# A change to a kernel

A Trainium2 kernel in raw Bass. Each change is traced through the code before it is run; then its result is given, and at the end why.

## The inputs

From the reference program:

~~~python
kernel_name = 'mk_gnn_preln_d1_gnn_r8_5a63aa'
_drawn_inputs = setup_inputs
def setup_inputs(seed: int=0):
    np.random.seed(seed)
    _w = jnp.asarray
    def _rec_inputs():
        import jax
        import jax.numpy as jnp
        _gk = jax.random.key(seed)
        x = -0.000202 + 1 * jax.random.normal(jax.random.fold_in(_gk, 1), (6250, 128), jnp.float32)
        src = jax.random.randint(jax.random.fold_in(_gk, 2), (100000,), 0, 6250, jnp.int32)
        dst = jax.random.randint(jax.random.fold_in(_gk, 3), (100000,), 0, 6250, jnp.int32)
        _o = jnp.argsort(dst, stable=True)
        src = src[_o]
        dst = dst[_o]
        edge_attr_128 = -8.16379e-05 + 0.999858 * jax.random.normal(jax.random.fold_in(_gk, 12), (100000, 128), jnp.float32)
        return (x, src, dst, edge_attr_128)
    x, src, dst, edge_attr_128 = _rec_inputs()
    def _L0_gnn_setup():
        import jax, jax.numpy as jnp
        import numpy as np
        N_NODES = 6250
        N_EDGES = 100000
        D = 128
        RRELU_SLOPE = (1.0 / 8.0 + 1.0 / 3.0) / 2.0
        def _layer(h, edge_feats, src, dst, deg, iso, Wn, Ws, Wi, num_nodes):
            msg = (h[src] + edge_feats) @ Wn.T
            agg = jax.ops.segment_sum(msg, dst, num_segments=num_nodes)
            agg = agg / jnp.maximum(deg, 1.0)[:, None]
            self_msg = jnp.where(iso[:, None], h @ Wi.T, h @ Ws.T)
            x = agg + self_msg
            return jnp.where(x >= 0, x, RRELU_SLOPE * x)
        key = jax.random.key(seed)
        ks = jax.random.split(key, 10)
        s = 1.0 / np.sqrt(D)
        return {'node_feats': jax.random.normal(ks[0], (N_NODES, D), dtype=jnp.float32), 'edge_feats': jax.random.normal(ks[1], (N_EDGES, D), dtype=jnp.float32), 'src': jax.random.randint(ks[2], (N_EDGES,), 0, N_NODES, dtype=jnp.int32), 'dst': jax.random.randint(ks[3], (N_EDGES,), 0, N_NODES, dtype=jnp.int32), 'Wn0': jax.random.uniform(ks[4], (D, D), jnp.float32, -s, s), 'Ws0': jax.random.uniform(ks[5], (D, D), jnp.float32, -s, s), 'Wi0': jax.random.uniform(ks[6], (D, D), jnp.float32, -s, s), 'Wn1': jax.random.uniform(ks[7], (D, D), jnp.float32, -s, s), 'Ws1': jax.random.uniform(ks[8], (D, D), jnp.float32, -s, s), 'Wi1': jax.random.uniform(ks[9], (D, D), jnp.float32, -s, s)}
    _L0_gnn_all = _L0_gnn_setup()
    _L0_gnn_in = {k: v for k, v in _L0_gnn_all.items() if k in ('Wn0', 'Ws0', 'Wi0', 'Wn1', 'Ws1', 'Wi1')}
    del _L0_gnn_all
    return {'x': x, 'src': src, 'dst': dst, 'edge_attr_128': edge_attr_128, 'L0_gnn_Wn0': _L0_gnn_in['Wn0'], 'L0_gnn_Ws0': _L0_gnn_in['Ws0'], 'L0_gnn_Wi0': _L0_gnn_in['Wi0'], 'L0_gnn_Wn1': _L0_gnn_in['Wn1'], 'L0_gnn_Ws1': _L0_gnn_in['Ws1'], 'L0_gnn_Wi1': _L0_gnn_in['Wi1']}
def setup_inputs(seed=0):
    import zlib
    import numpy as np
    out = dict(_drawn_inputs(seed))
    spreads = {}
    factors = {}
    for name, (base, spread) in spreads.items():
        noise = np.random.default_rng([zlib.crc32(name.encode()), seed]).standard_normal(out[name].shape)
        drawn = base * np.exp(spread * noise) if base else spread * noise
        out[name] = jnp.asarray(drawn.astype(out[name].dtype))
    for name, factor in factors.items():
        out[name] = (out[name] * factor).astype(out[name].dtype)
    return out
~~~

## The kernel

This version passes the check below. Parts that the changes do not touch are left out, as marked.

~~~python
import concourse.bass as bass
from concourse import mybir
from contextlib import ExitStack
def gnn_program(nc, x, src, dst, edge_attr, Wn0, Ws0, Wi0, Wn1, Ws1, Wi1, out):
    fp32 = mybir.dt.float32
    bf16 = mybir.dt.bfloat16
    i32 = mybir.dt.int32
    i16 = mybir.dt.int16
    ALU = mybir.AluOpType
    ACT = mybir.ActivationFunctionType
    AX = mybir.AxisListType
    ds = bass.ds
# ... lines 13 to 19 stand in the diff
    WINDOWS = -(-COLS // W)
    TABLE = WINDOWS * W
    TAIL_N = NODES - (BLOCKS - 1) * BLOCK
    NB = 5
    STEPS = BLOCKS // NB
    TILES = 2 * BLOCKS
    UNITS = 16
    CHUNKS = 14
    UNIT = P * CHUNKS
    SPAN = 4
    ALL_CHUNKS = UNITS * CHUNKS
    HALF = ALL_CHUNKS // 2
    CW = 14
    CODES = TILES * CW
    COUNTED = UNITS * UNIT
    SLOTS = 16
    QUADS = 4
    QS = SLOTS // QUADS
    GROUP = P * SLOTS
    FULL = (EDGES - COUNTED) // GROUP
    GROUPS = FULL + 1
    TAIL_P = (EDGES - COUNTED - FULL * GROUP) // SLOTS
# ... lines 42 to 44 left out
    BUILT0 = ALL_CHUNKS
    BUILT = ROUNDS * SLOTS
# ... lines 47 to 53 left out
    assert COUNTED + FULL * GROUP + TAIL_P * SLOTS == EDGES and 0 < TAIL_P <= P
    assert GROUPS == 3 + 4 * ROUNDS and FIRST_B + 2 * ROUNDS - 2 == BLOCKS - 3 and AT_END[4] == AT_END[3] + 1
    assert UNITS // 2 * CHUNKS == HALF and BLOCKS % NB == 0 and TAIL_N % 2 == 0
    G0, G1 = COUNTED, COUNTED + FULL * GROUP
    edge_full = edge_attr[G0:G1, :].rearrange("(g p k) d -> p g (k d)", p=P, k=SLOTS)
    edge_tail = edge_attr[G1:EDGES, :].rearrange("(p k) d -> p (k d)", k=SLOTS)
    edge_unit = edge_attr[0:COUNTED, :].rearrange("(u p k) d -> p u (k d)", p=P, k=CHUNKS)
    x_full = x[0:(BLOCKS - 1) * BLOCK, :].rearrange("(b p j) d -> p b (j d)", p=P, j=2)
    x_tail = x[(BLOCKS - 1) * BLOCK:NODES, :].rearrange("(p j) d -> p (j d)", j=2)
    out_full = out[0:(BLOCKS - 1) * BLOCK, :].rearrange("(b p j) d -> p b (j d)", p=P, j=2)
    out_tail = out[(BLOCKS - 1) * BLOCK:NODES, :].rearrange("(p j) d -> p (j d)", j=2)
    ctx = ExitStack()
    with ctx:
        def sb(name, shape, dt=fp32):
            return ctx.enter_context(nc.sbuf_tensor(name, shape, dt))
        def pb(name, shape):
            return ctx.enter_context(nc.psum_tensor(name, shape, fp32))
        def sem(name):
# ... lines 72 to 78 stand in the diff
        gath = sb("gath", [P, SLOTS, D])
        edge = sb("edge", [P, SLOTS, D])
        hot = sb("hot", [P, SLOTS, W])
        src_sb = sb("src_sb", [P, GROUPS, SLOTS], i32)
        dst_sb = sb("dst_sb", [P, GROUPS, SLOTS])
        idx = sb("idx", [P, SLOTS], i32)
        iota = sb("iota", [P, W])
        ones = sb("ones", [P, P])
# ... lines 87 to 101 stand in the diff
        iota_lane = sb("iota_lane", [P, P], bf16)
        iota_code = sb("iota_code", [P, CODES], i16)
        lane_hot = sb("lane_hot", [P, 2, P], bf16)
        code_hot = sb("code_hot", [P, 2, CODES], bf16)
        base_i = sb("base_i", [1, GROUPS + UNITS], i32)
        mixed_i = sb("mixed_i", [1, 1], i32)
        row_in = sb("row_in", [P, 2, D])
        mean = sb("mean", [P, BLOCK])
        h_lone = sb("h_lone", [P, BLOCK])
        h_met = sb("h_met", [P, BLOCK])
        made = sb("made", [P, BLOCK])
# ... lines 113 to 115 left out
        in_u_hot = u_hot[:, :, :].rearrange("p k w -> p (k w)")
        in_u_edge = u_edge[:, 2:CHUNKS, :].rearrange("p k d -> p (k d)")
        def nth(buffer, i, count=1):
            return buffer[:, i * BLOCK:(i + count) * BLOCK]
# ... lines 120 to 123 left out
        with ExitStack() as setup:
            def setup_sb(name, shape, dt=fp32):
                return setup.enter_context(nc.sbuf_tensor(name, shape, dt))
            dst_i = setup_sb("dst_i", [P, GROUPS, SLOTS], i32)
            w_raw = setup_sb("w_raw", [P, 6, D])
            u_dst_i = setup_sb("u_dst_i", [P, UNITS, CHUNKS], i32)
# ... lines 130 to 136 left out
            c_row = setup_sb("c_row", [1, 2, ALL_CHUNKS])
            c_bad = setup_sb("c_bad", [1, 4, ALL_CHUNKS])
# ... lines 139 to 145 left out
            b_row = setup_sb("b_row", [1, 2, BUILT])
            b_bad = setup_sb("b_bad", [1, 4, BUILT])
# ... lines 148 to 162 left out
        h_parts = sb("h_parts", [P, 3, TILES, D], bf16)
# ... lines 164 to 168 left out
        p_unit = pb("p_unit", [P, 512])
        p_prod = pb("p_prod", [P, 512])
# ... lines 171 to 213 left out
        s_added = sem("s_added")
        u_rows = sem("u_rows")
        u_hots = sem("u_hots")
        u_win = sem("u_win")
        u_win_added = sem("u_win_added")
        u_lane = sem("u_lane")
        u_code = sem("u_code")
        u_gap = sem("u_gap")
        u_cnt = sem("u_cnt")
        u_cnt_added = sem("u_cnt_added")
        u_zero = sem("u_zero")
        u_stored = sem("u_stored")
        u_count = [sem(f"u_count{h}") for h in range(2)]
        u_prod = sem("u_prod")
        u_prod_added = sem("u_prod_added")
        x_idx = sem("x_idx")
        x_gath = [sem(f"x_gath{kind}") for kind in range(2)]
        x_edge = [sem(f"x_edge{kind}") for kind in range(2)]
        x_moved = sem("x_moved")
        x_hot = sem("x_hot")
        x_win = sem("x_win")
        x_added = sem("x_added")
# ... lines 236 to 249 left out
        def general(engine):
            engine.wait_ge(s_base, 1)
            return engine.value_load(mixed_i[0:1, 0:1], min_val=0, max_val=1)
        def blocks_of(j, first):
            if first == 0:
                return [(FIRST_B, 0, 2)]
            if first is not None and first < LAG:
# ... lines 257 to 284 left out
        def _(sp):
# ... lines 286 to 311 left out
            def load_edges(q, g, n):
                at = slice(q * QS * D, (q + 1) * QS * D)
                to = edge[:, q * QS:(q + 1) * QS, :].rearrange("p k d -> p (k d)")
                sp.wait_ge(s_used, QUADS * n + (q + 1))
                if g is None:
                    sp.dma_start(to[0:TAIL_P, :], edge_tail[:, at]).then_inc(s_edge[q], 16)
                else:
                    sp.dma_start(to, edge_full[:, ds(g, 1), at].rearrange("p g n -> p (g n)")).then_inc(s_edge[q], 16)
            def store_block(layer, b, i, last=False):
# ... lines 321 to 328 left out
                else:
                    sp.dma_start(h_rows[1][:, ds(b, 1), :].rearrange("p b n -> p (b n)"),
                                 x_sb[:, ds(b, 1), :].rearrange("p b n -> p (b n)")).then_inc(n_store, 16)
                if layer:
                    sp.wait_ge(n_store, 16 * m + 16)
            def unit_rows(u):
                sp.wait_ge(u_win, u + 1)
                sp.dma_start(u_edge[:, :, :].rearrange("p k d -> p (k d)"),
                             edge_unit[:, ds(u, 1), :].rearrange("p u n -> p (u n)")).then_inc(u_rows, 16)
            def counts_of(half):
                return count[:, half, :, :].rearrange("p t w -> p (t w)")
            def store_counts(u, half):
                sp.wait_ge(u_cnt_added, CHUNKS * u + (CHUNKS + 1))
# ... lines 342 to 348 left out
            def end_loads(layer):
# ... lines 350 to 354 left out
                if layer:
                    for i in range(len(AT_END)):
                        to = end_x[:, 2 * i:2 * i + 2, :].rearrange("p k d -> p (k d)")
                        if AT_END[i] == BLOCKS - 1:
                            sp.dma_start(to[0:TAIL_N // 2, :], x_tail).then_inc(n_end_rows, 16)
                        else:
                            sp.dma_start(to, x_full[:, AT_END[i], :]).then_inc(n_end_rows, 16)
# ... lines 362 to 438 left out
            with sp.If(mixed_sp != 0):
# ... lines 440 to 446 left out
                with sp.Fori(0, FULL) as g:
                    sp.wait_ge(x_win, g * (WINDOWS - 1) + 1)
                    sp.dma_start(whole, edge_full[:, ds(g, 1), :].rearrange("p g n -> p (g n)")).then_inc(x_edge[0], 16)
# ... lines 450 to 465 left out
        def _(pool):
# ... lines 467 to 483 left out
            pool.affine_select(out=ident[:, :], in_=ident[:, :], compare_op=ALU.not_equal, fill=1.0,
                               base=0, pattern=[[-1, P]], channel_multiplier=1).then_inc(s_ident, 1)
# ... lines 486 to 489 left out
            pool.memset(count[:, 0, :, :], 0.0).then_inc(s_zeroed, 1)
# ... lines 491 to 505 left out
            for layer in range(2):
# ... lines 507 to 515 left out
                with pool.If(mixed_pool != 0):
                    for kind, (items, slots, _) in enumerate(KINDS):
                        with pool.Fori(0, items) as g:
                            pool.wait_ge(x_idx, g + (layer * (GROUPS + UNITS) + kind * GROUPS + 1))
# ... lines 520 to 523 left out
        def _(act):
# ... lines 525 to 542 left out
            for c in range(STEPS):
# ... lines 544 to 546 left out
                for t in range(2 * NB * c, 2 * NB * (c + 1)):
                    row = x_sb[:, t // 2, (t % 2) * D:(t % 2 + 1) * D]
                    ins = act.activation(row, row, ACT.Relu, bias=shift[:, t:t + 1], scale=rstd[:, t:t + 1])
                ins.then_inc(s_norm, 1)
# ... lines 551 to 555 left out
            def product_out(m, node=p_node, to=made[:, :]):
                act.wait_ge(n_prod, m + 1)
                act.activation(to, node, ACT.Copy).then_inc(n_made, 1)
            def part_of_h(layer, part, c):
                if part:
                    act.wait_ge(s_rest[part - 1], layer * STEPS + c + 1)
                act.activation(h_parts[:, part, 2 * NB * c:2 * NB * (c + 1), :].rearrange("p t d -> p (t d)"),
                               x_sb[:, NB * c:NB * (c + 1), :].rearrange("p b n -> p (b n)"),
                               ACT.Copy).then_inc(s_part[part], 1)
            def code_hots(c, half):
                act.wait_ge(u_cnt, c + 1)
                act.activation(code_hot[:, half, :], iota_code[:, :], ACT.Abs, bias=code[:, ds(c, 1)]).then_inc(u_gap, 1)
# ... lines 568 to 598 left out
            for layer in range(2):
# ... lines 600 to 639 left out
                with act.If(mixed_act != 0):
# ... lines 641 to 644 left out
                    for kind, (items, slots, w0) in enumerate(KINDS):
                        table = (src_sb, u_src)[kind]
                        with act.Fori(0, items) as g:
                            act.wait_ge(x_win, g * (WINDOWS - w0) + (x_start(layer, kind) + 1))
# ... lines 649 to 653 left out
        def _(dve):
            chain = [0]
            def link(ins):
                chain[0] += 1
                ins.then_inc(s_chain, 1)
                dve.wait_ge(s_chain, chain[0])
# ... lines 660 to 664 left out
            def moments(c):
                dve.wait_ge(s_x[c], 32 if c == STEPS - 1 else 16)
                for t in range(2 * NB * c, 2 * NB * (c + 1)):
                    ins = dve.bn_stats(stats[:, t, :], x_sb[:, t // 2, (t % 2) * D:(t % 2 + 1) * D])
                link(ins)
                for t in range(2 * NB * c, 2 * NB * (c + 1)):
                    ins = dve.bn_aggr(mv[:, t, :], stats[:, t, :])
                ins.then_inc(s_mv, 1)
# ... lines 673 to 683 left out
            link(dve.tensor_reduce(ends_part[:, 1, :], dst_sb[:, :, :], AX.X, ALU.max))
            link(dve.tensor_scalar(dst_sb[:, FULL, :], dst_sb[:, FULL, :], 0.0, float(2 * TABLE), ALU.is_lt, ALU.mult))
            link(dve.tensor_tensor(dst_sb[:, FULL, :], dst_sb[:, FULL, :], dst_i[:, FULL, :], ALU.add))
            dve.tensor_reduce(ends_part[:, 0, :], dst_sb[:, :, :], AX.X, ALU.min).then_inc(s_ends_part, 1)
            dve.wait_ge(s_chk, 32)
            link(dve.tensor_copy(u_dst[:, :, :], u_dst_i[:, :, :]))
            built = [t[:, :].unsqueeze(1) for t in (b_src, b_dst, b_tmp, b_tile, b_lane_f, b_code_f)]
            counted = [t[:, :, :] for t in (c_src, c_dst, c_tmp, c_tile, c_lane_f, c_code_f)]
            dve.wait_ge(s_chk_b, 2 * 16 * ROUNDS)
            for (_, c_d, _, _, _, code_f), least, most in ((counted, c_ends[:, 0, :], c_ends[:, 1, :]),
                                                          (built, b_ends[:, 0:1], b_ends[:, 1:2])):
                link(dve.tensor_copy(code_f, c_d))
                link(dve.tensor_reduce(least, code_f, AX.X, ALU.min))
                dve.tensor_reduce(most, code_f, AX.X, ALU.max).then_inc(s_chk_part, 1)
            for (c_s, _, tmp, tile, lane_f, code_f), least in ((counted, c_ends[:, 0, :]), (built, b_ends[:, 0:1])):
                rows_, parts_ = c_s.shape[0], c_s.shape[1]
                link(dve.tensor_scalar(tmp, c_s, 1, 127, ALU.arith_shift_right, ALU.bitwise_and))
                dve.tensor_copy(lane_f, tmp)
                link(dve.tensor_scalar(tile, c_s, 8, 1, ALU.arith_shift_right, ALU.logical_shift_left))
                link(dve.tensor_scalar(tmp, c_s, 1, None, ALU.bitwise_and))
                dve.tensor_tensor(code_f, least.unsqueeze(2).broadcast_to([rows_, parts_, P]), code_f, ALU.subtract)
                link(dve.tensor_tensor(tile, tile, tmp, ALU.add))
                dve.scalar_tensor_tensor(code_f, tile, float(-CW), code_f, ALU.mult, ALU.add).then_inc(s_chk_part, 1)
# ... lines 707 to 709 left out
            dve.wait_ge(s_ends, 1)
            link(dve.tensor_copy(ends[:, :, :], p_blk[0:1, 0:2 * GROUPS].rearrange("o (i g) -> o i g", i=2)))
            dve.wait_ge(s_chk_row, 1)
            link(dve.tensor_copy(c_row[:, :, :], p_unit[0:1, 0:2 * ALL_CHUNKS].rearrange("o (i c) -> o i c", i=2)))
            link(dve.tensor_copy(b_row[:, :, :], p_main[0:1, 0, 0:2 * BUILT].rearrange("o (i c) -> o i c", i=2)))
            dve.wait_ge(s_iota, 1)
            least, most = c_row[:, 0, :], c_row[:, 1, :]
            unit_least = least.rearrange("o (u c) -> o u c", c=CHUNKS)[:, :, 0:1]
# ... lines 718 to 724 stand in the diff
                dve.scalar_tensor_tensor(bad[:, 0, :], hi, float(1 - CW), lo, ALU.add, ALU.subtract)
                dve.scalar_tensor_tensor(bad[:, 1, :], lo, 1.0, hi, ALU.add, ALU.subtract)
                if each == CHUNKS:
                    link(dve.tensor_tensor(bad[:, 2, 1:], hi[:, 0:ALL_CHUNKS - 1], lo[:, 1:], ALU.subtract))
                    link(dve.tensor_copy(bad[:, 2, 0:1], bad[:, 0, 0:1]))
                else:
                    link(dve.tensor_tensor(items(bad[:, 2, :])[:, :, 1:], items(hi)[:, :, 0:each - 1], items(lo)[:, :, 1:],
                                           ALU.subtract))
                    link(dve.tensor_copy(items(bad[:, 2, :])[:, :, 0:1], items(bad[:, 0, :])[:, :, 0:1]))
# ... lines 734 to 740 stand in the diff
            dve.tensor_reduce(worst[:, 1:2], c_bad[:, :, :].rearrange("o i c -> o (i c)"), AX.X, ALU.max)
            dve.tensor_reduce(worst[:, 4:5], b_bad[:, :, :].rearrange("o i c -> o (i c)"), AX.X, ALU.max)
            dve.tensor_reduce(worst[:, 2:3], bound[:, GROUPS:GROUPS + UNITS], AX.X, ALU.max)
            link(dve.tensor_scalar(worst[:, 3:4], most[:, ALL_CHUNKS - 1:ALL_CHUNKS], float(1 - FIRST_B * BLOCK), None,
                                   ALU.add))
            link(dve.tensor_reduce(mixed[:, 0:1], worst[:, 0:5], AX.X, ALU.max))
            link(dve.tensor_scalar(mixed[:, 0:1], mixed[:, 0:1], 0.5, None, ALU.is_gt))
            link(dve.tensor_scalar(mixed[:, 1:2], mixed[:, 0:1], -1.0, 1.0, ALU.mult, ALU.add))
            link(dve.tensor_copy(bases[:, 0:GROUPS], ends[:, 0, :]))
            link(dve.tensor_scalar(bases[:, :], bases[:, :], float(TABLE - W), mixed[:, 1:2], ALU.min, ALU.mult))
            dve.tensor_copy(base_i[:, :], bases[:, :]).then_inc(s_bases, 1)
            dve.tensor_copy(mixed_i[:, :], mixed[:, 0:1]).then_inc(s_base, 1)
            dve.wait_ge(s_bases_t, 1)
            link(dve.tensor_copy(base_all[:, :], p_prod[:, 0:GROUPS + UNITS]))
            dve.tensor_tensor(dst_sb[:, :, :], dst_sb[:, :, :],
                              base_all[:, 0:GROUPS].unsqueeze(2).broadcast_to([P, GROUPS, SLOTS]), ALU.subtract)
            link(dve.tensor_tensor(u_dst[:, :, :], u_dst[:, :, :],
                                   base_all[:, GROUPS:GROUPS + UNITS].unsqueeze(2).broadcast_to([P, UNITS, CHUNKS]),
# ... lines 759 to 769 stand in the diff
                dve.tensor_tensor(into, into, p_main[:, 0, 0:W] if layer else p_main[:, :, 0:W],
                                  ALU.add).then_inc(s_done, 1)
            def base_of(g):
                return dve.value_load(base_i[0:1, ds(g, 1)], min_val=0, max_val=TABLE - W)
            def add_group(layer, g, n):
# ... lines 775 to 783 stand in the diff
                    if after:
                        after(q)
            def lane_hots(c, half):
# ... lines 787 to 808 stand in the diff
                    if s == 0 and not first:
                        add_unit_windows(u - 1)
                    add_counts(CHUNKS * u + 2 * s, count[:, half, :, :], 0)
                    one_hots(u_hot, u_dst, slice(2 * s, 2 * s + 2), u, u_hots)
                    add_counts(CHUNKS * u + (2 * s + 1), count[:, half, :, :], 1)
                if s == 5 and not first:
                    add_product(0, u + (GROUPS - 1), u - 1)
                if s >= 5 and not last:
# ... lines 817 to 819 left out
                    third = slice((s - 5) * TILES // 3, (s - 4) * TILES // 3)
                    dve.memset(count[:, 1 - half, third, :], 0.0).then_inc(u_zero, 1)
            def own_parts(layer, b, own, lone, met):
                rdeg = sums[:, 2, ds(b * BLOCK, BLOCK)].rearrange("f (p j) -> f p j", j=2)
                for to, op in ((lone, ALU.is_gt), (met, ALU.is_lt)):
                    ins = dve.scalar_tensor_tensor(to.rearrange("f (p j) -> f p j", j=2), rdeg, 1.5,
                                                   own.rearrange("f j p -> f p j"), op, ALU.mult)
                ins.then_inc(n_parts, 1)
            def mean_of(to, cols, total):
                return dve.scalar_tensor_tensor(to, sums[:, 2, cols], 1.0, total, ALU.min, ALU.mult)
            def parts(layer, b, i):
                m = i + layer * BLOCKS
                cols = ds(b * BLOCK, BLOCK)
                if layer:
                    mean_of(mean[:, :], cols, sums[:, 1, cols])
                else:
                    at = 3 * m + chain[0]
                    dve.tensor_scalar(sums[:, 2, cols], sums[:, 2, cols], 0.5, None, ALU.max).then_inc(s_chain, 1)
                    dve.tensor_tensor(mean[:, :], sums[:, 0, cols], sums[:, 1, cols], ALU.add).then_inc(s_chain, 1)
                    dve.wait_ge(s_chain, at + 2)
                    mark(dve)
                    dve.reciprocal(sums[:, 2, cols], sums[:, 2, cols]).then_inc(s_chain, 1)
# ... lines 842 to 849 left out
            def rows(layer, b, i):
                dve.wait_ge(n_out, i + (layer * BLOCKS + 1))
                if layer:
                    dve.tensor_tensor(y_rows[:, :, :], p_out, x_in[:, :, :], ALU.add).then_inc(n_rows, 1)
# ... lines 854 to 860 left out
            def end_rdegs():
                for batch in range(2):
                    cols = end_cols(batch)
                    dve.tensor_scalar(sums[:, 2, cols], sums[:, 2, cols], 0.5, None, ALU.max).then_inc(n_wide, 1)
                for batch in range(2):
                    cols = end_cols(batch)
                    dve.wait_ge(n_wide, batch + 1)
                    dve.reciprocal(sums[:, 2, cols], sums[:, 2, cols]).then_inc(n_wide, 1)
            def end_means(layer, batch):
# ... lines 870 to 874 left out
                else:
                    dve.tensor_tensor(means, sums[:, 0, cols], sums[:, 1, cols], ALU.add).then_inc(n_wide, 1)
# ... lines 877 to 881 left out
            def end_rows_out(layer, i):
                dve.wait_ge(n_out, layer * BLOCKS + IN_ROUNDS + i + 1)
                if layer:
                    to = end_x[:, 2 * i:2 * i + 2, :]
                    dve.tensor_tensor(to, end_in[i], to, ALU.add).then_inc(n_rows, 1)
# ... lines 887 to 889 left out
            def end_blocks(layer):
                def act_on(i):
                    leaky(layer, IN_ROUNDS + i, end_made[i])
                dve.wait_ge(s_added, sum(GATHERED[:layer + 1]) + 1)
# ... lines 894 to 901 left out
                dve.wait_ge(u_prod_added, PRODUCTS[layer] + 1)
# ... lines 903 to 910 left out
            def weights_out():
                for i in range(2):
                    dve.wait_ge(s_wt, i + 1)
                    dve.tensor_copy(wT[:, 3 * i:3 * i + 3, :],
                                    p_cnt[:, i, 0:3 * D].rearrange("p (n d) -> p n d", n=3)).then_inc(s_wc, 1)
            def codes_out():
                dve.wait_ge(s_chk_t, 1)
                dve.tensor_copy(lane[:, 0:BUILT0 + BUILT], p_cnt[:, 0, 0:BUILT0 + BUILT])
                link(dve.tensor_copy(code[:, 0:BUILT0 + BUILT], p_cnt[:, 1, 0:BUILT0 + BUILT]))
                dve.sem_inc(s_chk_out, 1)
            def rest_of_h(layer, part, c):
                dve.wait_ge(s_part[part], layer * STEPS + c + 1)
                piece = x_sb[:, NB * c:NB * (c + 1), :].rearrange("p b n -> p (b n)")
                dve.tensor_tensor(piece, piece, h_parts[:, part, 2 * NB * c:2 * NB * (c + 1), :].rearrange(
                    "p t d -> p (t d)"), ALU.subtract).then_inc(s_rest[part], 1)
            def round_(layer, j, first=None):
# ... lines 927 to 929 left out
                for gi in range(4):
                    n = 4 * j + (3 + gi)
                    def after(q, gi=gi):
                        if not layer and (gi or first != 0):
                            u = 2 * j + (gi - 1) // 2
                            unit_step(u, (gi - 1) % 2 * 4 + q, (gi - 1) // 2 % 2, first=(first == 0 and gi in (1, 2)))
                        if gi - 1 in at_group and q == 1:
                            leaky(layer, at_group[gi - 1][1])
                        if gi - 1 in at_group and q == 2:
                            rows(layer, *at_group[gi - 1])
                    group(layer, n, n + n0, after=after)
                    if gi in at_group:
                        dve.wait_ge(s_added, n + (n0 + 1))
                        parts(layer, *at_group[gi])
            def add_built(c):
                for h in range(2):
                    add_counts(c + h, count_b, h)
            def round_1(j, first=None, last=False):
# ... lines 948 to 954 stand in the diff
                            add_built(SLOTS * j + (BUILT0 + SLOTS + 2 * q))
                        if pos - 1 in blocks and q == 1:
                            leaky(1, blocks[pos - 1][1])
                        if pos - 1 in blocks and q == 2:
                            rows(1, *blocks[pos - 1])
                        if q == 3:
# ... lines 961 to 972 stand in the diff
            mixed_dve = None
            for layer in range(2):
                n0 = layer * GROUPS
                if not layer:
                    codes_out()
                    weights_out()
                group(layer, 0, n0, first=True)
                if not layer:
                    mixed_dve = general(dve)
                chained = chain[0]
                with dve.If(mixed_dve == 0):
                    if not layer:
                        for part in range(2):
                            for c in range(STEPS):
                                rest_of_h(0, part, c)
                        dve.wait_ge(s_part[2], STEPS)
                        for h in range(2):
                            lane_hots(h, h)
                        dve.memset(sums[:, 0, 0:COLS], 0.0).then_inc(u_zero, 1)
                        dve.wait_ge(u_zero, 1)
                    else:
                        dve.wait_ge(n_store, 16 * BLOCKS)
                        dve.memset(count_b, 0.0).then_inc(u_zero, 1)
                    for g in range(1, 3):
                        def split(q, g=g):
                            for part in range(2):
                                c = QUADS * (g - 1) + q - part
                                if layer and 0 <= c < STEPS:
                                    rest_of_h(1, part, c)
                            if layer and g == 2:
                                add_built(BUILT0 + 2 * q)
                        group(layer, g, g + n0, after=split)
                    if layer:
                        rounds_1(dve, round_1)
                        leaky(1, IN_ROUNDS - 1)
                        rows(1, ROUNDS - 1 - LAG, IN_ROUNDS - 1)
                    else:
                        for j in range(LAG):
                            round_(0, j, first=j)
                        with dve.Fori(LAG, ROUNDS) as j:
                            round_(0, j)
# ... lines 1014 to 1018 left out
                with dve.If(mixed_dve != 0):
                    if not layer:
                        dve.wait_ge(s_h0, 16 * STEPS)
                        dve.memset(sums[:, 0, 0:COLS], 0.0).then_inc(u_zero, 1)
                        dve.wait_ge(u_zero, 1)
                    with dve.Fori(1, GROUPS) as g:
                        group(layer, g, g + n0)
                    add_group(layer, GROUPS - 1, n0 + GROUPS - 1)
                    dve.wait_ge(s_added, n0 + GROUPS + 1)
                    for kind, (items, slots, w0) in enumerate(KINDS):
                        table = (dst_sb, u_dst)[kind]
                        moves = x_start(layer, kind) + layer * (GROUPS + 2 * UNITS) + kind * GROUPS
                        per_item = WINDOWS - w0 + 1 + kind
                        with dve.Fori(0, items) as g:
                            here = table[:, ds(g, 1), :].rearrange("p g k -> p (g k)")
                            if kind:
                                dve.tensor_scalar(here, here, float(W), None, ALU.add).then_inc(x_moved, 1)
                                dve.wait_ge(x_moved, g * per_item + (moves + 1))
                                mark(dve)
                            with dve.Fori(0, WINDOWS - w0) as w:
                                m = g * (WINDOWS - w0) + w + x_start(layer, kind)
                                dve.tensor_scalar(here, here, float(-W), None, ALU.add).then_inc(x_moved, 1)
                                dve.wait_ge(x_moved, g * per_item + w + (moves + kind + 1))
# ... lines 1042 to 1045 left out
                            dve.tensor_scalar(here, here, float((WINDOWS - 1) * W), None, ALU.add).then_inc(x_moved, 1)
# ... lines 1047 to 1053 left out
        def _(pe):
# ... lines 1055 to 1063 left out
            for i in range(2):
# ... lines 1065 to 1067 left out
                ins = nc.tensor.transpose(p_main[0:1, 0, i * BUILT:(i + 1) * BUILT], b_ends[:, i:i + 1], ident[:, :])
            ins.then_inc(s_chk_row, 1)
            pe.wait_ge(s_ends_out, 2)
            for i in range(2):
                ins = nc.tensor.transpose(p_blk[0:1, i * GROUPS:(i + 1) * GROUPS], ends_group[:, i:i + 1],
                                          ident[0:GROUPS, 0:GROUPS])
            ins.then_inc(s_ends, 1)
            pe.wait_ge(s_chk_part, 4)
            for i, (table, b_table) in enumerate(((c_lane_f, b_lane_f), (c_code_f, b_code_f))):
                for h in range(2):
                    nc.tensor.transpose(p_cnt[:, i, h * HALF:(h + 1) * HALF], table[:, h, :], ident[0:HALF, 0:HALF])
                ins = nc.tensor.transpose(p_cnt[:, i, BUILT0:BUILT0 + BUILT], b_table[:, :], ident[:, :])
            ins.then_inc(s_chk_t, 1)
            pe.wait_ge(s_bases, 1)
            nc.tensor.matmul(p_prod[:, 0:GROUPS + UNITS], ones[0:1, :], bases[:, :], start=True,
                             stop=True).then_inc(s_bases_t, 1)
            def turn_weights():
                pe.wait_ge(s_w, 16 * 6)
                pe.wait_ge(s_chk_out, 1)
                for i in range(2):
                    for n in range(3):
                        ins = nc.tensor.transpose(p_cnt[:, i, n * D:(n + 1) * D], w_raw[:, 3 * i + n, :], ident[:, :])
                    ins.then_inc(s_wt, 1)
            def ones_of(hots, k):
                return hots[:, k, :].bitcast(bf16).rearrange("p (w t) -> p w t", t=2)[:, :, 1]
            def slot(layer, k, slots=SLOTS):
                begin, end = k == 0, k == slots - 1
                ins = nc.tensor.matmul(p_main[:, 0, 0:W], gath[:, k, :], hot[:, k, :], start=begin, stop=end)
                if not layer:
                    nc.tensor.matmul(p_main[:, 2, 0:W], ones_b[:, :], ones_of(hot, k), start=begin, stop=end)
                    ins = nc.tensor.matmul(p_main[:, 1, 0:W], edge[:, k, :], hot[:, k, :], start=begin, stop=end)
                return ins
            def group(layer, n, after=None):
                pe.wait_ge(s_added, n + 1)
                for q in range(QUADS):
                    pe.wait_ge(s_hot, QUADS * n + (q + 1))
                    pe.wait_ge(s_gath[q], 16 * QS * n + 16 * QS)
                    if not layer:
                        pe.wait_ge(s_edge[q], 16 * n + 16)
                    for k in range(q * QS, (q + 1) * QS):
                        ins = slot(layer, k)
                    ins.then_inc(s_used, 1)
                    if after:
                        after(q)
            def product(v, counts, t0, t1, ready=None):
                if t0 == 0:
                    pe.wait_ge(u_prod_added, v + 1)
                    pe.wait_ge(*ready)
# ... lines 1116 to 1122 stand in the diff
            def unit_product(u, half, s):
                product(u, count[:, half, :, :], TILES * s // 5, TILES * (s + 1) // 5,
                        (u_cnt_added, CHUNKS * u + (CHUNKS + 1)))
            def chunk(c, h):
                pe.wait_ge(u_lane, c + 1)
                pe.wait_ge(u_code, c + 1)
                pe.wait_ge(u_cnt_added, c + 1)
                for i in range(2):
                    ins = nc.tensor.matmul(p_cnt[:, i, 0:CODES // 2], lane_hot[:, h, :],
                                           code_hot[:, h, i * (CODES // 2):(i + 1) * (CODES // 2)],
                                           start=True, stop=True)
                ins.then_inc(u_cnt, 1)
            UNIT_EDGES = {5: range(0, 7), 6: range(7, 12), 7: range(12, CHUNKS)}
            def unit_step(u, s, half, first=False):
                if s < 7:
                    chunk(CHUNKS * u + 2 * s, 0)
                if s < 5 and not first:
                    unit_product(u - 1, 1 - half, s)
                if s == 5:
                    pe.wait_ge(u_rows, 16 * u + 16)
                    pe.wait_ge(u_win_added, u + 1)
# ... lines 1144 to 1156 stand in the diff
                loads = 16 * (layer + 1)
                pe.wait_ge(n_row_in[layer], loads * i + loads)
                turn(row_in, p_in)
            def turn(rows, to):
                for j in range(2):
                    ins = nc.tensor.transpose(to[:, j, :], rows[:, j, :], ident[:, :])
                ins.then_inc(n_in, 1)
            def products(layer, i, node=p_node, mean=mean, h_met=h_met, h_lone=h_lone):
                pe.wait_ge(n_parts, i + (layer * BLOCKS + 1))
                for n, part in enumerate((mean, h_met, h_lone)):
                    ins = nc.tensor.matmul(node, wT[:, 3 * layer + n, :], part[:, :], start=(n == 0), stop=(n == 2))
                ins.then_inc(n_prod, 1)
            def turn_out(layer, i, buffer=made, to=p_out):
                pe.wait_ge(n_act, i + (layer * BLOCKS + 1))
                pairs = buffer[:, :].rearrange("f (p j) -> f p j", j=2)
                for j in range(2):
                    ins = nc.tensor.transpose(to[:, j, :], pairs[:, :, j], ident[:, :])
                ins.then_inc(n_out, 1)
            def end_blocks(layer):
# ... lines 1176 to 1189 left out
                pe.wait_ge(u_prod_added, PRODUCTS[layer] + 1)
# ... lines 1191 to 1200 left out
            def round_(layer, j, first=None):
                n0 = layer * GROUPS
                at_group = {g: i for _, i, g in blocks_of(j, first)}
                for gi in range(4):
                    if gi in at_group:
                        turn_in(layer, at_group[gi])
                    def after(q, gi=gi):
                        s = gi % 2 * 4 + q
                        if gi in at_group and q == 1:
                            products(layer, at_group[gi])
                        if gi in at_group and q == 2:
                            turn_out(layer, at_group[gi])
                        u = 2 * j + gi // 2
                        unit_step(u, s, gi // 2, first=(first == 0 and gi < 2))
                    group(layer, 4 * j + (n0 + 3 + gi), after=after)
            def round_1(j, first=None, last=False):
                blocks = blocks_1(j, first)
                for pos in range(3):
                    n = 3 * j + (GROUPS + 3 + pos)
                    counts = (count_b, count[:, 0, :, :], count[:, 1, :, :])[pos]
# ... lines 1221 to 1224 left out
                    def after(q, pos=pos, counts=counts, ready=ready):
                        if pos in blocks and q == 1:
                            products(1, blocks[pos][1])
                        if pos in blocks and q == 2:
                            turn_out(1, blocks[pos][1])
                        build = pos > 0 and not last
                        c = SLOTS * j + (BUILT0 + SLOTS + 8 * (pos - 1) + 2 * q)
                        if build:
                            chunk(c, 0)
                        product(3 * j + (UNITS + pos), counts, TILES * q // 4, TILES * (q + 1) // 4, ready)
                        if build:
                            chunk(c + 1, 1)
                    group(1, n, after=after)
            mixed_pe = None
            for layer in range(2):
# ... lines 1240 to 1263 left out
                with pe.If(mixed_pe != 0):
                    with pe.Fori(1, GROUPS) as g:
                        group(layer, g + n0)
                    for kind, (items, slots, w0) in enumerate(KINDS):
                        with pe.Fori(0, items) as g:
                            pe.wait_ge(x_gath[kind], 16 * slots * g + 16 * slots * (items * layer + 1))
                            if not layer:
                                pe.wait_ge(x_edge[kind], 16 * g + 16)
                            mark(pe)
                            with pe.Fori(0, WINDOWS - w0) as w:
# ... lines 1274 to 1276 left out
                                for k in range(slots):
                                    ins = slot(layer, k, slots)
                                ins.then_inc(x_win, 1)
# ... lines 1280 to 1298 left out
~~~

## The check

Each version is built for the chip and then run in the instruction-level simulator with its race detector on. The run must end, and the outputs must be finite and agree with the reference within bounds. A version can fail by a data race, a semaphore race, a deadlock, NaN or inf, wrong values, a read of memory that it has not written, or a refusal by the build. The simulator fills memory that was never written with NaN and refuses most reads of bytes that still belong to an earlier tile.

## Change 1, to the kernel above

~~~diff
--- before.py
+++ after.py
@@ -13,7 +13,8 @@
     P = 128
     NODES, D = x.shape
     EDGES = src.shape[0]
-    W = 140
+    W = 144
+    WU = 128
     BLOCK = 256
     BLOCKS = -(-NODES // BLOCK)
     COLS = BLOCKS * BLOCK
@@ -72,7 +73,7 @@
             return ctx.enter_context(nc.semaphore(name))
         h_dram = [nc.dram_tensor(f"h{layer}_rows", (COLS, D), fp32, kind="Internal").ap() for layer in range(2)]
         h_rows = [h.rearrange("(b p j) d -> p b (j d)", p=P, j=2) for h in h_dram]
-        count_dram = nc.dram_tensor("count_units", (UNITS, P, TILES * W), bf16, kind="Internal").ap()
+        count_dram = nc.dram_tensor("count_units", (UNITS, P, TILES * WU), bf16, kind="Internal").ap()
         count_units = count_dram.rearrange("u p n -> p u n")
         sums = sb("sums", [P, 3, TABLE])
         x_sb = sums[:, 0, 0:COLS].rearrange("p (b n) -> p b n", n=2 * D)
@@ -87,15 +88,15 @@
         ones_b = sb("ones_b", [P, P], bf16)
         ident = sb("ident", [P, P])
         wT = sb("wT", [P, 6, D])
-        u_space = sb("u_space", [P, CHUNKS * (D + W)])
+        u_space = sb("u_space", [P, max(CHUNKS * (D + WU), TILES * W // 2)])
         u_edge = u_space[:, 0:CHUNKS * D].rearrange("p (k d) -> p k d", d=D)
-        u_hot = u_space[:, CHUNKS * D:CHUNKS * (D + W)].rearrange("p (k w) -> p k w", w=W)
+        u_hot = u_space[:, CHUNKS * D:CHUNKS * (D + WU)].rearrange("p (k w) -> p k w", w=WU)
         count_b = u_space[:, 0:TILES * W // 2].bitcast(bf16).rearrange("p (t w) -> p t w", w=W)
         x_in = edge[:, 10:12, :]
         y_rows = edge[:, 12:14, :]
         u_src = sb("u_src", [P, UNITS, CHUNKS], i32)
         u_dst = sb("u_dst", [P, UNITS, CHUNKS])
-        count = sb("count", [P, 2, TILES, W], bf16)
+        count = sb("count", [P, 2, TILES, WU], bf16)
         c_off = sb("c_off", [1, ALL_CHUNKS + BUILT], i32)
         lane = sb("lane", [P, ALL_CHUNKS + BUILT + 2])
         code = sb("code", [P, ALL_CHUNKS + BUILT + 2])
@@ -718,7 +719,8 @@
             link(dve.tensor_copy(bases[:, GROUPS:GROUPS + UNITS], unit_least.rearrange("o u c -> o (u c)")))
             dve.scalar_tensor_tensor(excess[:, 0, :], ends[:, 1, :], float(1 - W), ends[:, 0, :], ALU.add, ALU.subtract)
             dve.tensor_tensor(excess[:, 1, :], bound[:, 0:GROUPS], ends[:, 0, :], ALU.subtract)
-            for row, bad, each, off in ((c_row, c_bad, CHUNKS, c_off[:, 0:BUILT0]), (b_row, b_bad, SLOTS, c_off[:, BUILT0:])):
+            for row, bad, each, width, off in ((c_row, c_bad, CHUNKS, WU, c_off[:, 0:BUILT0]),
+                                               (b_row, b_bad, SLOTS, W, c_off[:, BUILT0:])):
                 def items(ap, each=each):
                     return ap.rearrange("o (u c) -> o u c", c=each)
                 lo, hi = row[:, 0, :], row[:, 1, :]
@@ -734,7 +736,7 @@
                 link(dve.tensor_tensor(items(bad[:, 3, :]), items(lo),
                                        items(lo)[:, :, 0:1].broadcast_to([1, lo.shape[1] // each, each]), ALU.subtract))
                 link(dve.tensor_copy(off, bad[:, 3, :]))
-                link(dve.tensor_scalar(bad[:, 3, :], bad[:, 3, :], float(CW - W), None, ALU.add))
+                link(dve.tensor_scalar(bad[:, 3, :], bad[:, 3, :], float(CW - width), None, ALU.add))
             link(dve.tensor_tensor(bound[:, GROUPS:GROUPS + UNITS], bound[:, GROUPS:GROUPS + UNITS],
                                    bases[:, GROUPS:GROUPS + UNITS], ALU.subtract))
             dve.tensor_reduce(worst[:, 0:1], excess[:, :, :].rearrange("o i g -> o (i g)"), AX.X, ALU.max)
@@ -759,11 +761,12 @@
                                    ALU.subtract))
             dve.wait_ge(s_zeroed, 1)
             def one_hots(to, table, k, g, s_ready):
+                width = to.shape[2]
                 dve.tensor_tensor(
                     to[:, k, :],
-                    iota[:, :].unsqueeze(1).broadcast_to([P, k.stop - k.start, W]),
+                    iota[:, 0:width].unsqueeze(1).broadcast_to([P, k.stop - k.start, width]),
                     table[:, ds(g, 1), k].rearrange("p g k -> p (g k)").unsqueeze(2).broadcast_to(
-                        [P, k.stop - k.start, W]),
+                        [P, k.stop - k.start, width]),
                     ALU.is_equal).then_inc(s_ready, 1)
             def add_window(layer, start, s_done):
                 into = sums[:, 1, ds(start, W)] if layer else sums[:, :, ds(start, W)]
@@ -775,9 +778,11 @@
                 base = base_of(g)
                 dve.wait_ge(s_used, QUADS * n + 2 * QUADS)
                 add_window(layer, base, s_added)
-            def group(layer, g, n, first=False, after=None, last_g=None):
+            def group(layer, g, n, first=False, after=None, last_g=None, built_added=None):
                 for q in range(QUADS):
                     if q == QUADS - 1 and not first:
+                        if built_added is not None:
+                            dve.wait_ge(u_prod_added, built_added)
                         add_group(layer, g - 1 if last_g is None else last_g, n - 1)
                     dve.wait_ge(s_used, QUADS * n + (q + 1))
                     one_hots(hot, dst_sb, slice(q * QS, (q + 1) * QS), g, s_hot)
@@ -787,22 +792,22 @@
                 dve.tensor_scalar(lane_hot[:, half, :], iota_lane[:, :], lane[:, ds(c, 1)], None,
                                   ALU.is_equal).then_inc(u_lane, 1)
             def add_counts(c, counts, h):
-                off = dve.value_load(c_off[0:1, ds(c, 1)], min_val=0, max_val=W - CW)
+                off = dve.value_load(c_off[0:1, ds(c, 1)], min_val=0, max_val=counts.shape[2] - CW)
                 dve.wait_ge(u_cnt, c + 3)
                 into = counts[:, :, ds(off, CW)].rearrange("p (i t) w -> p i t w", i=2)
                 dve.tensor_tensor(into, into, p_cnt[:, :, 0:CODES // 2].rearrange("p i (t w) -> p i t w", w=CW),
                                   ALU.add).then_inc(u_cnt_added, 1)
                 lane_hots(c + 2, h)
-            def add_product(layer, item, v):
+            def add_product(layer, item, v, width=WU):
                 base = base_of(item)
                 dve.wait_ge(u_prod, v + 1)
-                into = sums[:, layer, ds(base, W)]
-                dve.tensor_tensor(into, into, p_prod[:, 0:W], ALU.add).then_inc(u_prod_added, 1)
+                into = sums[:, layer, ds(base, width)]
+                dve.tensor_tensor(into, into, p_prod[:, 0:width], ALU.add).then_inc(u_prod_added, 1)
             def add_unit_windows(u):
                 base = base_of(u + GROUPS)
                 dve.wait_ge(u_win, u + 2)
-                into = sums[:, 1:3, ds(base, W)]
-                dve.tensor_tensor(into, into, p_unit[:, 0:2 * W].rearrange("p (i w) -> p i w", i=2),
+                into = sums[:, 1:3, ds(base, WU)]
+                dve.tensor_tensor(into, into, p_unit[:, 0:2 * WU].rearrange("p (i w) -> p i w", i=2),
                                   ALU.add).then_inc(u_win_added, 1)
             def unit_step(u, s, half, first=False, last=False):
                 if s < 7:
@@ -948,7 +953,7 @@
                 blocks = blocks_1(j, first)
                 for pos, gi in enumerate(POSITIONS):
                     g, n = 4 * j + (3 + gi), 3 * j + (GROUPS + 3 + pos)
-                    def after(q, pos=pos):
+                    def after(q, pos=pos, n=n):
                         if pos == 0:
                             add_built(SLOTS * j + (BUILT0 + 8 + 2 * q))
                         if pos == 2 and not last:
@@ -961,12 +966,14 @@
                             if pos == 0 and first != 0:
                                 add_product(1, 2 * j + (GROUPS - 1), 3 * j + (UNITS - 1))
                             if pos == 1:
-                                add_product(1, 4 * j + 4, 3 * j + UNITS)
+                                dve.wait_ge(s_added, n + 1)
+                                add_product(1, 4 * j + 4, 3 * j + UNITS, W)
                                 if not last:
                                     dve.memset(count_b, 0.0).then_inc(u_zero, 1)
                             if pos == 2:
                                 add_product(1, 2 * j + GROUPS, 3 * j + (UNITS + 1))
-                    group(1, g, n, after=after, last_g=4 * j + 3 if pos == 1 else None)
+                    group(1, g, n, after=after, last_g=4 * j + 3 if pos == 1 else None,
+                          built_added=3 * j + (UNITS + 2) if pos == 2 else None)
                     if pos in blocks:
                         dve.wait_ge(s_added, n + 1)
                         parts(1, *blocks[pos])
@@ -1116,7 +1123,7 @@
                     mark(pe)
                 for t in range(t0, t1):
                     for part in range(3):
-                        ins = nc.tensor.matmul(p_prod[:, 0:W], h_parts[:, part, t, :], counts[:, t, :],
+                        ins = nc.tensor.matmul(p_prod[:, 0:counts.shape[2]], h_parts[:, part, t, :], counts[:, t, :],
                                                start=(t == 0 and part == 0), stop=(t == TILES - 1 and part == 2))
                 if t1 == TILES:
                     ins.then_inc(u_prod, 1)
@@ -1144,13 +1151,13 @@
                 if s >= 5:
                     pe.wait_ge(u_hots, 7 * u + s)
                     for k in UNIT_EDGES[s]:
-                        ins = nc.tensor.matmul(p_unit[:, 0:W], u_edge[:, k, :], u_hot[:, k, :], start=(k == 0),
+                        ins = nc.tensor.matmul(p_unit[:, 0:WU], u_edge[:, k, :], u_hot[:, k, :], start=(k == 0),
                                                stop=(k == CHUNKS - 1))
                 if s < 7:
                     chunk(CHUNKS * u + (2 * s + 1), 1)
                 else:
                     for k in range(CHUNKS):
-                        ins = nc.tensor.matmul(p_unit[:, W:2 * W], ones_b[:, :], ones_of(u_hot, k), start=(k == 0),
+                        ins = nc.tensor.matmul(p_unit[:, WU:2 * WU], ones_b[:, :], ones_of(u_hot, k), start=(k == 0),
                                                stop=(k == CHUNKS - 1))
                     ins.then_inc(u_win, 1)
             def turn_in(layer, i):
~~~

### Trace

1. Hunks in order.
- H1: `W` 140→144, new `WU = 128`; touches `WINDOWS`, `TABLE`, `sums`, `hot`, `iota`, `p_main` widths.
- H2: `count_dram` rows become `TILES * WU`.
- H3: `u_space` size, `u_hot` width `WU`; `count_b` keeps `W`; `count` width `WU`.
- H4, H5: the range check `bad[:, 3, :]` uses `CW - width`, `WU` for counted chunks, `W` for built ones.
- H6: `one_hots` takes its width from `to`.
- H7: DVE `group` gains a wait on `u_prod_added` before `add_group`.
- H8: `add_counts` bound from `counts.shape[2]`; `add_product` width argument; `add_unit_windows` width `WU` on `sums`, `p_unit`.
- H9: `n=n` bound in `after`.
- H10: `dve.wait_ge(s_added, n + 1)` before the built product, which is passed `W`; `built_added` at `pos == 2`.
- H11: PE product writes `p_prod[:, 0:counts.shape[2]]`.
- H12: PE unit matmuls into `p_unit[:, 0:WU]` and `p_unit[:, WU:2 * WU]`.

2. Constants. BLOCKS = 25, COLS = 6400, TILES = 50. WINDOWS = ceil(6400/144) = 45, TABLE = 6480 (before: 46 × 140 = 6440). COUNTED = 16 × 1792 = 28672; remainder 71328; FULL = 34, GROUPS = 35, TAIL_P = 1696/16 = 106, ROUNDS = 8. The printed asserts do not contain `W`.

3. Space per partition. `sums` grows 3 × 40 × 4 = 480 B, `hot` 256 B, `iota` 16 B. `u_space`: max(14 × 256, 3600) = 3600 words against 3752, down 608 B. `count`: 25600 B against 28000 B. The net is a shrink of about 2.2 KiB. `count_b` spans `u_space[:, 0:3600]`, exactly the allocation; 7200 bf16 = 50 × 144.

4. Aliases. `in_u_hot` now has 14 × 128 = 1792 words, exactly 7 blocks of 256, against 1960 before. Does `nth` run past it? 1960/256 also gives only 7 whole blocks, so whole-block indices still fit. The uses, lines 120 to 123, are left out. `in_u_edge` is unchanged.

5. Unwritten words. `count_b` now reaches words 3584 to 3599, which neither `u_edge` nor `u_hot` covers. In layer 1 `dve.memset(count_b, 0.0).then_inc(u_zero, 1)` writes all of it before `add_built(BUILT0 + 2 * q)` at `g == 2`. The words are written before use.

6. Do unit windows fit 128? A unit holds 1792 sorted edges at a mean of 16 per node: about 112 nodes. The node count for 1792 edges spreads by about sqrt(1792)/16 ≈ 2.6. The check requires `lo - unit_least + 14 - 128 <= 0.5`, so the last chunk's offset is at most 114. That offset covers 13 × 128 = 1664 edges, about 104 nodes, spread about 2.55. The limit lies roughly 4 spreads away, over 16 units: it very probably holds. With `hi - lo <= 13`, the largest destination offset is 127, inside the 128-wide `u_hot`. Built groups: 15 × 128 = 1920 edges, 120 nodes, limit 130 (126 before); groups: 128 nodes against 143. `mixed` is expected to be 0, so the `mixed == 0` branch runs.

7. The general branch is still built. It uses `slot(layer, k, slots)` with `hot` and `p_main[:, :, 0:W]`, and steps `u_dst` by `W`. The one-hot lines 1042 to 1045 are left out; the PE side reads `hot`, width 144, consistent with `W`.

8. Unit bases. `bases = min(bases, TABLE - W)` = min(·, 6336). Unit bases lie below about 1800 and are untouched. `ds(base, 128)` and `ds(base, 144)` with maximum 6336 end at or below 6480. Columns 6400 to 6479 of `sums[:, 0]` lie beyond `x_sb`, as 6400 to 6439 did; real bases stay under 6250, so reach is at most 6393, below COLS. The `bound` values are written in left-out lines.

9. PSUM shapes. `p_unit[:, 0:128]` and `[128:256]` in one 512-column bank; DVE reads `0:256` as (2, 128), matching. The second group's `start=True` at `s == 7` follows all edge matmuls (`UNIT_EDGES[7]` ends at k = 13). The Trainium skill's page "PSUM — Partial Sum Buffer" states that a first matmul clears bits, not data, so the finished first sum survives. `ones_of(u_hot, k)` yields 128 columns against a 128-wide output.

10. Product widths. Layer 1 PE: `counts = (count_b, count[:, 0], count[:, 1])[pos]`, index `3j + UNITS + pos`. So v = 3j+16 is 144 wide, 3j+17 and 3j+18 are 128. DVE: `add_product(1, 4j+4, 3j+16, W)` reads 144; `3j+17` and `3j+15` (previous round's pos 2) default to 128. Every product starts with `start=True` and writes all columns its reader takes. The widths agree. The last add is in left-out lines and takes the default 128, right for a `count` half.

11. Semaphore offsets. PE `product(v)` waits `u_prod_added >= v + 1` for add v−1, so the base is 1 and add v leaves v+2; `u_prod_added >= PRODUCTS + 1` agrees. Likewise PE `group` waits `s_added >= n + 1`, so `add_group(n-1)` leaves n+1.

12. New wait `s_added >= n + 1`, pos 1, q = 3. In `group`, q = 3 issues `add_group(layer, last_g, n - 1)` first, then `one_hots`, then `after(3)`. For j = 0: n = 39, the add of group 38 leaves 40, wait 40. For j = 7: n = 60, wait 61. The increment comes from an instruction already issued on DVE, so it is satisfiable. `s_added` has only DVE increments, in order, and the next comes after this wait: one increment meets it. It orders window 4j+3 before the overlapping window 4j+4.

13. New wait `built_added` = 3j+18 at pos 2, q = 3. Add v = 3j+16 leaves 3j+18 and was issued in pos 1. j = 0: 18; j = 7: 39. The add of 3j+17 comes later, in `after(3)` of pos 2. No cycle arises, and the value has one source. `built_added is not None` tests identity, which is safe for loop expressions.

14. Do wider windows create new overlaps in `sums[:, 1]`? Groups two apart start about 256 nodes apart, more than 144. Pos 1 adds window 4j+3, then 4j+4 (closed by step 12); pos 2 adds the previous gathered group, next to 4j+4 (closed by step 13). Unit windows narrowed and trail the groups, which begin near node 1792. `parts` timing against wider windows rests on `bound`, which feeds `mixed`; its lines are left out.

15. `add_counts` bounds: 114 for `count`, 130 for `count_b`, equal to the limits of step 6. `count_dram` rows, 6400 bf16, match `counts_of(half)`, 50 × 128. The `third` memsets index tiles only. `iota[:, 0:128]` is a plain prefix slice.

16. Weighing. No certain fault appears in the printed lines. The riskiest new access is the 144-wide `add_product` into `sums[:, 1]` beside neighbouring windows, closed by `dve.wait_ge(s_added, n + 1)` and `dve.wait_ge(u_prod_added, built_added)`. Residual risks are a `W` left in hidden lines that touch `count` or `u_hot`, and a unit exceeding offset 114. The version is expected to pass.

Verdict before the run: it passes the check (chance of passing: 80 in 100).

### Result

The version failed with a data race.

~~~text
RaceCondition: Single-core race (core 0)
READ(u_space) without proper synchronization with prior op WRITE(u_space) which is DVE instruction #1263, but this READ is only synchronized with DVE instructions through #1260.
Prior Instruction I-7838 : DVE Memset out=[dt.uint32@u_space_set:[[3600, 128], [1, 3600]]] mode=Const constant=0  update:S[u_zero]++1
Current Instruction I-7856 : DVE TensorTensor out=[dt.bfloat16@u_space_set:R[DVE_tmp_7859][[7200, 128], [144, 50], [1, 14]]] in=[dt.bfloat16@u_space_set:R[DVE_tmp_7859][[7200, 128], [144, 50], [1, 14]], dt.float32@p_cnt_set:[[1024, 128], [512, 2], [1, 350]]] op=AluOpType.add  update:S[u_cnt_added]++1
~~~

## Why change 1 failed

Another version passed the same check. Against the failing version:

~~~diff
--- before.py
+++ after.py
@@ -223,6 +223,7 @@
         u_cnt = sem("u_cnt")
         u_cnt_added = sem("u_cnt_added")
         u_zero = sem("u_zero")
+        b_zero = sem("b_zero")
         u_stored = sem("u_stored")
         u_count = [sem(f"u_count{h}") for h in range(2)]
         u_prod = sem("u_prod")
@@ -957,6 +958,8 @@
                         if pos == 0:
                             add_built(SLOTS * j + (BUILT0 + 8 + 2 * q))
                         if pos == 2 and not last:
+                            if q == 0:
+                                dve.wait_ge(b_zero, j + 2)
                             add_built(SLOTS * j + (BUILT0 + SLOTS + 2 * q))
                         if pos - 1 in blocks and q == 1:
                             leaky(1, blocks[pos - 1][1])
@@ -969,13 +972,15 @@
                                 dve.wait_ge(s_added, n + 1)
                                 add_product(1, 4 * j + 4, 3 * j + UNITS, W)
                                 if not last:
-                                    dve.memset(count_b, 0.0).then_inc(u_zero, 1)
+                                    dve.memset(count_b, 0.0).then_inc(b_zero, 1)
                             if pos == 2:
                                 add_product(1, 2 * j + GROUPS, 3 * j + (UNITS + 1))
                     group(1, g, n, after=after, last_g=4 * j + 3 if pos == 1 else None,
                           built_added=3 * j + (UNITS + 2) if pos == 2 else None)
                     if pos in blocks:
                         dve.wait_ge(s_added, n + 1)
+                        if pos == 1:
+                            dve.wait_ge(u_prod_added, 3 * j + (UNITS + 2))
                         parts(1, *blocks[pos])
             mixed_dve = None
             for layer in range(2):
@@ -999,7 +1004,7 @@
                         dve.wait_ge(u_zero, 1)
                     else:
                         dve.wait_ge(n_store, 16 * BLOCKS)
-                        dve.memset(count_b, 0.0).then_inc(u_zero, 1)
+                        dve.memset(count_b, 0.0).then_inc(b_zero, 1)
                     for g in range(1, 3):
                         def split(q, g=g):
                             for part in range(2):
@@ -1007,6 +1012,8 @@
                                 if layer and 0 <= c < STEPS:
                                     rest_of_h(1, part, c)
                             if layer and g == 2:
+                                if q == 0:
+                                    dve.wait_ge(b_zero, 1)
                                 add_built(BUILT0 + 2 * q)
                         group(layer, g, g + n0, after=split)
                     if layer:
~~~

The message pairs a DVE memset of all 3600 words of `u_space`, which is `count_b`, with the DVE add in `add_counts` that reads it (50 rows of 144, 14 wide). The message's rule: on DVE a read needs a wait or an explicit drain covering the earlier write, even on one engine.

The memset is the one in `round_1`. After the first memset, `rest_of_h(1, 1, 0)` waits on `s_part[1]`, which ACT raises only after a later DVE increment of `s_rest[0]`, so the read at `g == 2` is synchronized past that memset. At `pos == 1`, `q == 3` DVE issues the group add, `one_hots`, `add_product`, then the memset, which fits #1260 to #1263. `dve.wait_ge(s_added, n + 1)` reaches only the first. At `pos == 2`, the printed waits before the add are on `s_used` and `u_cnt`, not on `u_zero`.

The repair makes both memsets increment `b_zero` and waits for 1, then `j + 2`; the second wait supplies the missing ordering. It drops those `u_zero` increments without altering any wait, so nothing waited on them.

The same lines stand in the passing kernel. No printed wait protected them there, and why the check stayed quiet is not shown.

The Trainium skill's page "VectorE: DVE Perf Modes" calls a same-engine read-after-write unsafe without a semaphore, but measured that one intervening DVE op removes it. The checker is stricter. A `one_hots` lies between the two here, so likely only the checker objects (not run on a chip).

The trace in hindsight. Step 5 stopped short. Its "The words are written before use." holds for the first memset, but it argued from issue order on DVE and looked at no other memset. It never asked who waits on the `u_zero` increment.

No step visited the second memset, printed in the diff directly under the changed `add_product(1, 4 * j + 4, 3 * j + UNITS, W)`. Step 12 listed the instructions before the new wait but not those after it. Listing the printed waits between that memset and the next `add_built` (`s_added`, `s_used`, `u_cnt`) would have shown that none covers it. The change itself added same-engine waits beside it, a sign that such pairs needed checking.

Step 14 left `parts` to `bound`. The repair also waits on `u_prod_added` before `parts` at `pos == 1`, likely a second unordered DVE pair (not run).

The recounted numbers in steps 2, 3, 6, 8, 12 and 13 hold. Step 16's "No certain fault" is the false statement: the second memset stands in the printed diff, and no printed wait orders it before the next `add_built`.

To carry over. In raw Bass, when a change resizes a buffer that DVE memsets and then accumulates into, find every memset of it and the wait or explicit drain that covers it before the next DVE read. Do so even where those lines are unchanged from a version that passed.
